# A change to a kernel

A Trainium2 kernel in raw Bass. Each change is traced through the code before it is run; then its result is given, and at the end why.

## The kernel

This version passes the check below. Parts that the changes do not touch are left out, as marked.

~~~python
from contextlib import ExitStack
import numpy as np
import concourse.bass as bass
from concourse import mybir
F32 = mybir.dt.float32
BF16 = mybir.dt.bfloat16
U32 = mybir.dt.uint32
ALU = mybir.AluOpType
ACT = mybir.ActivationFunctionType
AX = mybir.AxisListType
P = 128
B, S, D = 4, 256, 256
TOK = B * S
NT = TOK // P
QT = S // P
KD = D // P
H0, QL, KVL, DN, DR, DV = 16, 192, 64, 128, 64, 128
PAIRS = H0 // 2
UNITS = 2 * B
LATW = QL + KVL + 2 * DR
E0, TOPK0, F0, FS, CAP = 32, 4, 176, 704, 128
FH = F0 // 2
NF = -(-FS // P)
SETS = 2
EPP = 5
LOOPED = PAIRS - 2
TURNS = {(0, 0): 0, (1, 2): 1, (3, 1): 2, (4, 2): 3, (6, 1): 4}
GATES = {(0, 2): 0, (2, 1): 1, (4, 0): 2, (5, 2): 3, (7, 1): 4}
HIDDEN = {(0, 2): 0, (2, 1): 1, (4, 1): 2, (5, 2): 3, (7, 1): 4}
FIRST_ROWS, FIRST_GATE, FIRST_HIDDEN = (6, 1), (7, 1), (7, 1)
# ... lines 31 to 33 left out
NB = S // CHUNK
GROUPS = 8
HG = H1 // 2
F1, E1, R1 = 896, 8, 32
ER = E1 * R1
NF1 = F1 // P
CH = 512
BIG = 1e30
HUGE = 3e38
def columns(spec):
    at, out = 0, {}
    for name, n in spec:
        out[name] = (at, n)
        at += n
    return out, at
CF, CF_N = columns([("ident", P), ("q_even", S), ("q_odd", S), ("q_sin", S), ("k_cos", QT * DR), ("k_sin", QT * DR),
# ... lines 50 to 52 left out
CB, CB_N = columns([("ident", P), ("before", P), ("ones", P), ("causal", P)])
BC, BC_N = columns([("lat_w", QL + KVL), ("lat_b", QL + KVL), ("w_norm", D), ("o_norm", D1)])
SMALL = 2304
REGIONS = (SMALL, 4 * NT * D, 17920, 8448, 9728)
SB_COLS = CF_N + BC_N + NT * D + sum(REGIONS)
def tables():
    cf = np.zeros((P, CF_N), np.float32)
    cb = np.zeros((P, CB_N), np.float32)
    def put(name, a):
        at, n = CF[name]
        cf[:, at:at + n] = np.asarray(a, np.float32).reshape(P, n)
    def putb(name, a):
        at, n = CB[name]
        cb[:, at:at + n] = a
# ... lines 67 to 80 left out
    put("iota", np.tile(np.arange(E0), (P, 1)))
    inv1 = (1.0 / np.float32(10000.0) ** (np.arange(0, D1, 2).astype(np.float32) / np.float32(D1))).astype(np.float32)
# ... lines 83 to 88 left out
    def rows(a):
        return np.repeat(a.reshape(QT, P, 1, NB), H1, 2).transpose(1, 0, 2, 3)
# ... lines 91 to 93 left out
    put("later", np.tile(NB - 1 - np.arange(NB), (P, 1)))
# ... lines 95 to 97 left out
    put("slot_expert", np.tile(np.arange(ER) // R1, (P, 1)))
# ... lines 99 to 105 left out
def lay_out(a):
    f = {k: np.asarray(v) for k, v in a.items()}
    def tiles(w):
        return w.reshape(-1, P, w.shape[1]).transpose(1, 0, 2)
    def rep(*v):
        return np.tile(np.concatenate(v)[None, :], (P, 1))
    def swap(w):
        return np.concatenate([w[..., DR // 2:, :], w[..., :DR // 2, :]], -2)
# ... lines 114 to 146 left out
class Strip:
    def __init__(self, whole, at, n):
        self.whole, self.at, self.end = whole, at, at + n
    def take(self, *shape):
        n = int(np.prod(shape))
        assert self.at + n <= self.end, "the strip is full"
        ap = self.whole[:, self.at:self.at + n]
        self.at += n
        if len(shape) == 2:
            return ap.rearrange("p (a b) -> p a b", b=shape[1])
        if len(shape) == 3:
            return ap.rearrange("p (a b c) -> p a b c", b=shape[1], c=shape[2])
        return ap
    def take_b(self, *shape):
        n = int(np.prod(shape))
        ap = self.take(n // 2).bitcast(BF16)
        if len(shape) == 2:
            return ap.rearrange("p (a b) -> p a b", b=shape[1])
        if len(shape) == 3:
            return ap.rearrange("p (a b c) -> p a b c", b=shape[1], c=shape[2])
        return ap
def along(ap, *dims):
    for at, n in dims:
        ap = ap.unsqueeze(at)
        shape = list(ap.shape)
        shape[at] = n
        ap = ap.broadcast_to(shape)
    return ap
def at_least(eng, sem, n):
    if not isinstance(n, int) or n > 0:
        eng.wait_ge(sem, n)
def program(nc, t, y):
    ctx = ExitStack()
    with ctx:
        def sem(name):
            return ctx.enter_context(nc.semaphore(name))
        sb = ctx.enter_context(nc.sbuf_tensor("sb", [P, SB_COLS], F32))
        cb = ctx.enter_context(nc.sbuf_tensor("cb", [P, CB_N], BF16))
        bank = [ctx.enter_context(nc.psum_tensor(f"bank{i}", [P, 512], F32)) for i in range(8)]
        whole = Strip(sb, 0, SB_COLS)
        cf = whole.take(CF_N)
        rows = whole.take(BC_N)
        acc = whole.take(NT, D)
        small = whole.take(SMALL)
        region1 = whole.take(4 * NT * D)
        region2 = whole.take(17920)
        region3 = whole.take(8448)
        region4 = whole.take(9728)
        def strip(region):
            return Strip(region, 0, region.shape[1])
        def table(name, *shape):
            at, n = CF[name]
            ap = cf[:, at:at + n]
            if len(shape) == 2:
                return ap.rearrange("p (a b) -> p a b", b=shape[1])
            return ap
        def row(name):
            at, n = BC[name]
            return rows[:, at:at + n]
        def tableb(name):
            at, n = CB[name]
            return cb[:, at:at + n]
        ident, identb = table("ident"), tableb("ident")
        sm = Strip(small, 0, SMALL)
        stats = sm.take(NT, 6)
        mv = sm.take(NT, 2)
# ... lines 213 to 226 left out
        picked = strip(region1).take(NT * TOPK0, D)
        r2 = strip(region2)
        lat = r2.take(NT, LATW)
        w_lat = r2.take(KD, LATW)
# ... lines 231 to 235 left out
        zeros = small[:, SMALL - D:SMALL]
        r2 = strip(region2)
        qb = [r2.take(2, TOK) for _ in range(2)]
        q_tmp = r2.take(CH)
# ... lines 240 to 242 left out
        w_vo = r2.take(PAIRS, D)
        r3 = strip(region3)
        xe = r3.take(SETS, D)
        w_gu = [r3.take(KD, 2 * F0) for _ in range(SETS)]
        w_dn = [r3.take(2, D) for _ in range(SETS)]
        xeT = [r3.take(KD, P) for _ in range(2)]
        e_act, e_gu, e_hid = r3.take(2, 2, P), r3.take(2, 2, P), r3.take(2, 2, P)
        ye = r3.take(SETS, D)
        r4 = strip(region4)
        w_pair = [r4.take(2 * QL + 2 * 3 * KVL + 2 * D) for _ in range(2)]
# ... lines 253 to 269 left out
        logit1, expo1, prob1 = sm.take(NT, E1), sm.take(NT, E1), sm.take(NT, E1)
        max1, sum1, inv1 = sm.take(NT), sm.take(NT), sm.take(NT)
        top1, top1_at, chosen1 = sm.take(NT, 8), sm.take(NT, 8).bitcast(U32), sm.take(NT, 2)
        share = sm.take(NT, 2)
        bias_g = sm.take(2, QT, HG * NB)
        o_var, o_sd, o_inv = sm.take(NT, H1), sm.take(NT, H1), sm.take(NT, H1)
        assert sm.at <= SMALL - D
        r1 = strip(region1)
        x1T = r1.take(KD, TOK)
        qkT = r1.take(4, TOK)
        v_tok = r1.take(NT, D)
        r1 = Strip(region1, KD * TOK, 4 * TOK + NT * D)
        w2, a2, b2 = r1.take(NF1, D), r1.take(NF1, ER), r1.take(2, D)
        oT = r1.take(KD, TOK)
        xn1 = strip(region2).take(NT, D)
        r2 = strip(region2)
        am_first = [r2.take(2, TOK) for _ in range(2)]
        am_step = [r2.take(2, TOK) for _ in range(2)]
        phase = r2.at
        r2.take(NT * D)
        qk_tok = r2.take(NT, 2 * D)
        rope_tmp = r2.take(2, 2, 2 * D)
        kmean = r2.take(KD, B, H1 * NB)
        kblock = r2.take(KD, B * NB)
        r2 = Strip(region2, phase, NT * D)
        expert_of = [r2.take_b(NT, ER) for _ in range(2)]
        first_maskT = Strip(region2, phase + 7936, TOK).take_b(2, TOK)
        r2 = Strip(region2, phase, region2.shape[1] - phase)
        q_head = [r2.take(HG, S) for _ in range(2)]
        masked = r2.take(4, 3 * P)
        probs1 = r2.take(4, 3 * P)
        probs1T = r2.take(2, 3 * P)
        r2 = Strip(region2, phase, region2.shape[1] - phase)
        h_first = r2.take(NF1, CH)
        h_both = r2.take(NF1, CH)
        f_act, f_hid = r2.take(2, CH), r2.take(2, CH)
        squares = h_both.rearrange("p f n -> p (f n)")[:, 0:NT * D].rearrange("p (t h d) -> p (t h) d", h=H1, d=D1)
        r3 = strip(region3)
        w_qkvg = r3.take(KD, 3 * D + E1)
        w_o1, a13, w13 = r3.take(KD, D), r3.take(KD, 2 * ER), r3.take(KD, 2 * F1)
        rank = r3.take(NT, H1 * NB)
        share_rep = r3.take(4, P)
        r3 = strip(region3)
        am2, am2_tmp = r3.take(2, CH), r3.take(CH)
        r4 = strip(region4)
        b13 = r4.take(2, 2 * F1)
        second_maskT, step_maskT = r4.take_b(2, TOK), r4.take_b(2, TOK)
        shareT = r4.take(2, TOK)
        o_tok = r4.take(NT, D)
        r4 = strip(region4)
        score_blk = r4.take(NT * H1, NB)
        beats_first = [r4.take_b(QT * H1, NB - d) for d in range(1, NB)]
        beats_rest = [r4.take_b((NT - QT) * H1, NB - d) for d in range(1, NB)]
        assert r4.at <= 2 * 2 * F1
        buf = nc.dram_tensor("expert_in", [E0 * CAP, D], F32).ap()
        res = nc.dram_tensor("expert_out", [E0 * CAP, D], F32).ap()
        x_in = [sem(f"x_in{i}") for i in range(4)]
        cf_in, cb_in, rows_in, lat_in, route_in = (sem(n) for n in ("cf_in", "cb_in", "rows_in", "lat_in", "route_in"))
        up_in, down_in, zero_set, zero_in = (sem(n) for n in ("up_in", "down_in", "zero_set", "zero_in"))
        ln_stats, ln_mv, ln_var, ln_sd, ln_rstd = (sem(n) for n in ("ln_stats", "ln_mv", "ln_var", "ln_sd", "ln_rstd"))
        xn_done, ms_step, ms_var, ms_sd, ms_inv, x2_done = (
            sem(n) for n in ("xn_done", "ms_step", "ms_var", "ms_sd", "ms_inv", "x2_done"))
        acc_done = sem("acc_done")
        turned, turned_out = sem("turned"), sem("turned_out")
        lat_mm, lat_out, logit_mm = sem("lat_mm"), sem("lat_out"), sem("logit_mm")
        lat_st, lat_ag, lat_vr, lat_sdev, lat_rs, lat_norm, lat_scaled, lat_rope, lat_done = (
# ... lines 336 to 358 left out
        qkv_mm, rope_mul, rope_add, v_out, qkT_mm, qkT_out = (
            sem(n) for n in ("qkv_mm", "rope_mul", "rope_add", "v_out", "qkT_mm", "qkT_out"))
        kmean_set, kmean_done, blk_mm, blk_step = (sem(n) for n in ("kmean_set", "kmean_done", "blk_mm", "blk_step"))
        blk_beats, blk_count, rest_beats, rest_count = (
            sem(n) for n in ("blk_beats", "blk_count", "rest_beats", "rest_count"))
        r1_step, r1_sub, r1_exp, r1_own, r1_share = (sem(n) for n in ("r1_step", "r1_sub", "r1_exp", "r1_own", "r1_share"))
        fill_mm, fill_out, step_mask, low_rank = (sem(n) for n in ("fill_mm", "fill_out", "step_mask", "low_rank"))
        bl_q, bl_bias, bl_s, bl_min, bl_exp, bl_inv, bl_t, bl_tout, bl_v, bl_o = (
            sem(n) for n in ("bl_q", "bl_bias", "bl_s", "bl_min", "bl_exp", "bl_inv", "bl_t", "bl_tout", "bl_v", "bl_o"))
# ... lines 368 to 371 left out
        def fills():
            out = [("low", j, h, c) for j in range(2) for h in range(2) for c in range(TOK // CH)]
            out += [("mask", k, h, c) for k in range(2) for h in range(2) for c in range(TOK // CH)]
            return out + [("share", k, 0, c) for k in range(2) for c in range(TOK // CH)]
        def turn_bank(g):
            return g % 4 if g < 8 else (2 if g < 12 else 6) + g % 2
        def uses():
            out = [(0, 0)]
            for f in range(1, NF1):
                out += [(f, 0), (f - 1, 1)]
            return out + [(NF1 - 1, 1)]
        first_heads, rest_heads = slice(0, QT * H1), slice(QT * H1, NT * H1)
        def compare(eng, heads, beats, step):
            for d in range(1, NB):
                eng.tensor_tensor(beats[d - 1], score_blk[:, heads, 0:NB - d], score_blk[:, heads, d:NB], ALU.is_ge)\
                    .then_inc(step, 1)
        def count(eng, heads, beats, step, n):
            ranks = rank.rearrange("p t (h n) -> p (t h) n", n=NB)[:, heads, :]
            for d in range(1, NB):
                eng.tensor_tensor(ranks[:, :, d:NB], ranks[:, :, d:NB], beats[d - 1], ALU.add).then_inc(step, 1)
                eng.wait_ge(step, n + 2 * d - 1)
                eng.tensor_tensor(ranks[:, :, 0:NB - d], ranks[:, :, 0:NB - d], beats[d - 1], ALU.subtract)\
                    .then_inc(step, 1)
                eng.wait_ge(step, n + 2 * d)
        block = ctx.enter_context(nc.Block())
        @block.sync
        def _(sp):
# ... lines 399 to 408 left out
            def expert_gate_up(e, s):
                sp.dma_start(w_gu[s], t["w_gate_up"][bass.ds(e, 1)].rearrange("o p k n -> p (o k) n"))\
                    .then_inc(ew_in[s], 16)
            def expert_down(e, s):
                sp.dma_start(w_dn[s][0:FH], t["w_down"][bass.ds(e, 1)].rearrange("o p k n -> p (o k) n"))\
                    .then_inc(ed_in[s], 16)
            def expert_rows(e, s):
                sp.dma_start(xe[:, s, :], buf[bass.ds(e * CAP, CAP), :]).then_inc(eb_in[s], 16)
# ... lines 417 to 419 left out
            sp.wait_ge(zero_set, 1)
            sp.dma_start(buf.rearrange("(r p) d -> p r d", p=P), along(zeros, (1, E0))).then_inc(zero_in, 16)
            def pair_weights(p, i):
                half = [w_eff[i][:, k, :].rearrange("p (g c) -> p g c", g=2)[:, :, DR:3 * DR] for k in range(2)]
                rope = t["w_rope"][bass.ds(p, 1)].rearrange("o l g c -> l (o g) c")
                sp.dma_start(w_pair[i], t["w_pair"][bass.ds(p, 1)].rearrange("o p n -> p (o n)")).then_inc(pair_in[i], 16)
                sp.dma_start(half[0], rope[0:P]).then_inc(pair_in[i], 16)
                sp.dma_start(half[1][0:QL - P], rope[P:QL]).then_inc(pair_in[i], 16)
# ... lines 428 to 434 left out
            def next_experts(base, odd):
                for j in range(EPP):
                    e, s = base + j, (odd + j) % SETS
                    sp.wait_ge(ex_g, e + 1)
                    expert_rows(e + SETS, s)
                    expert_gate_up(e + SETS, s)
                    sp.wait_ge(ex_done, e + 1)
                    expert_down(e + SETS, s)
# ... lines 443 to 469 left out
        def _(pool):
# ... lines 471 to 499 left out
            pool.wait_ge(op_mm, NT)
            pool.memset(kmean, 0.0).then_inc(kmean_set, 1)
            for i in range(NT):
                pool.wait_ge(rope_mul, 3 * i + 3)
# ... lines 504 to 516 left out
        def _(act):
# ... lines 518 to 521 left out
            def turned_copy(g, dst):
                act.wait_ge(turned, g + 1)
                act.activation(dst[:, :, (g % 4) * 2 * P:(g % 4 + 1) * 2 * P],
                               bank[turn_bank(g)][:, :].rearrange("p (k n) -> p k n", k=KD), ACT.Copy)\
                    .then_inc(turned_out, 1)
# ... lines 527 to 544 left out
            def expert_tanh(e, s):
                act.wait_ge(ex_g, e + 1)
                act.activation(e_act[0:FH, s], bank[1][0:FH, 0:2 * P].rearrange("p (f n) -> p f n", f=2), ACT.Tanh,
                               scale=0.5).then_inc(ex_act, 1)
            def experts_in(u, base, odd, count=EPP):
                for place in range(3):
                    j = GATES.get((u, place), count)
                    if j < count:
                        expert_tanh(base + j + 1, (odd + j + 1) % 2)
            def unit(p, u):
                g = UNITS * p + u
                copy_probsT(act, g - 3, (u - 3) % 4)
                act.wait_ge(at_min, g + 1)
                at_least(act, at_t, g - 3)
                for q in range(QT):
                    act.activation(probs[:, u % 4, q, :], bank[3 + u % 2][:, q * S:(q + 1) * S], ACT.Exp, scale=-1.0,
                                   bias=row_min[:, u % 4, q:q + 1], accum_out=row_sum[:, u % 4, q:q + 1])\
                        .then_inc(at_exp, 1)
            def copy_probsT(act, g, slot):
                if isinstance(g, int) and g < 0:
                    return
                act.wait_ge(at_t, g + 1)
                at_least(act, at_pv, g - 1)
                act.activation(probsT[:, slot % 2], bank[5 + slot % 2][:, :].rearrange("p (a b) -> p a b", a=QT), ACT.Copy)\
                    .then_inc(at_tout, 1)
# ... lines 570 to 583 left out
            for i in range(NT):
                act.wait_ge(ln_mv, NT + i + 1)
                act.activation(sd[:, i:i + 1], mv[:, i, 1:2], ACT.Sqrt, bias=table("eps_norm")).then_inc(l1_sd, 1)
                if i in (3, 5, 7):
                    turned_copy(8 + (i - 3) // 2, x1T)
# ... lines 589 to 601 left out
            for n, (what, j, h, c) in enumerate(fills()):
                act.wait_ge(fill_mm, n + 1)
                cols = slice(c * CH, (c + 1) * CH)
                dst = {"low": am_step[j][:, h, cols], "mask": (first_maskT, second_maskT)[j][:, h, cols],
                       "share": shareT[:, j, cols]}[what]
                act.activation(dst, bank[4 + n % 4][:, :], ACT.Copy).then_inc(fill_out, 1)
            def unit1(g, u):
                copy_probs1T(g - 2, (u - 2) % HG)
                act.wait_ge(bl_min, 2 * g + 2)
                at_least(act, bl_t, g - 3)
                at_least(act, bl_inv, g - 3)
                for q, (a, b) in enumerate(((0, P), (P, 3 * P))):
                    act.activation(probs1[:, u % 4, a:b], masked[:, u % 4, a:b], ACT.Exp, scale=-1.0,
                                   bias=row_min[:, u % 4, q:q + 1], accum_out=row_sum[:, u % 4, q:q + 1])\
                        .then_inc(bl_exp, 1)
            def copy_probs1T(g, u):
                if isinstance(g, int) and g < 0:
                    return
                act.wait_ge(bl_t, g + 1)
                at_least(act, bl_v, g - 1)
                act.activation(probs1T[:, u % 2, :], bank[5 + u % 2][:, 0:3 * P], ACT.Copy).then_inc(bl_tout, 1)
# ... lines 623 to 647 left out
        def _(dve):
# ... lines 649 to 654 left out
            dve.wait_ge(ln_mv, NT)
            dve.tensor_scalar(var, mv[:, :, 1], 1e-5, None, ALU.add).then_inc(ln_var, 1)
            dve.wait_ge(ln_sd, 1)
            dve.reciprocal(rstd, sd).then_inc(ln_rstd, 1)
            dve.wait_ge(ln_rstd, 1)
            dve.tensor_tensor(ms, mv[:, :, 1], rstd, ALU.mult).then_inc(ms_step, 1)
            for i in range(NT):
# ... lines 662 to 666 left out
                if i == 1:
                    dve.wait_ge(ms_step, 2)
                    dve.tensor_scalar(ms, ms, 1e-6, None, ALU.add).then_inc(ms_var, 1)
            dve.wait_ge(ms_sd, 1)
            dve.reciprocal(rrms, sd2).then_inc(ms_inv, 1)
# ... lines 672 to 684 left out
            dve.wait_ge(lat_ag, 2 * NT)
            dve.tensor_scalar(lat_var, lat_mv[:, :, 1], 1e-5, None, ALU.add).then_inc(lat_vr, 1)
            scores = [bank[6 + i][:, :].rearrange("p (t n) -> p t n", t=4) for i in range(2)]
            for i in range(2):
                dve.wait_ge(logit_mm, 4 * i + 4)
                dve.tensor_reduce(route_max[:, 4 * i:4 * i + 4], scores[i][:, :, 0:E0], AX.X, ALU.max).then_inc(rt_max, 1)
            for i in range(2):
                dve.wait_ge(rt_max, i + 1)
                dve.tensor_tensor(logit[:, 4 * i:4 * i + 4, :], scores[i][:, :, 0:E0],
                                  along(route_max[:, 4 * i:4 * i + 4], (2, E0)), ALU.subtract).then_inc(rt_sub, 1)
                dve.tensor_copy(gate_z[:, 4 * i:4 * i + 4], scores[i][:, :, E0]).then_inc(rt_sub, 1)
            dve.wait_ge(lat_sdev, 1)
# ... lines 697 to 720 left out
            dve.tensor_reduce(route_sum, expo, AX.X, ALU.add).then_inc(rt_step, 1)
            dve.tensor_scalar(gate1, gate_e, 1.0, None, ALU.add).then_inc(rt_step, 1)
            dve.wait_ge(rt_step, 2)
            dve.reciprocal(route_inv, route_sum).then_inc(rt_step, 1)
            dve.reciprocal(gate, gate1).then_inc(rt_step, 1)
            dve.wait_ge(rt_step, 4)
            dve.tensor_tensor(prob, expo, along(route_inv, (2, E0)), ALU.mult).then_inc(rt_step, 1)
            dve.wait_ge(rt_step, 5)
            for i in range(NT):
# ... lines 730 to 751 left out
            pos = bank[6][:, 0:NT * E0].rearrange("p (t e) -> p t e", e=E0)
            dve.tensor_tensor(onehot, onehot, along(pos, (2, TOPK0)), ALU.mult).then_inc(rt_step, 1)
            n = 9 + 2 * NT
            dve.wait_ge(rt_step, n)
            dve.tensor_reduce(place4, flat, AX.X, ALU.add).then_inc(rt_step, 1)
            dve.wait_ge(rt_step, n + 1)
            dve.tensor_scalar(over, place4, CAP - 0.5, None, ALU.is_gt).then_inc(rt_step, 1)
            dve.tensor_scalar(clipped, place4, CAP - 1.0, None, ALU.min).then_inc(rt_step, 1)
            dve.wait_ge(rt_step, n + 3)
            dve.scalar_tensor_tensor(source_f, chosen_flat, float(CAP), clipped, ALU.mult, ALU.add).then_inc(rt_step, 1)
# ... lines 762 to 777 left out
            def rows_out(s):
                dve.tensor_copy(xeT[s], bank[1][:, 0:KD * P].rearrange("p (k n) -> p k n", k=KD)).then_inc(ex_tout, 1)
            def results_out(e, s, rows):
                dve.wait_ge(ex_done, e + 1)
                dve.wait_ge(ye_free, e + 1)
                dve.tensor_copy(ye[:, s, :], bank[1][:, KD * P:KD * P + D]).then_inc(ex_y, 1)
                if rows:
                    rows_out(1 - s)
            def hidden(e, s):
                dve.wait_ge(ex_act, e + 1)
                gate_up = bank[1][0:FH, :].rearrange("p (j f n) -> p j f n", j=2, f=2)
                dve.scalar_tensor_tensor(e_gu[0:FH, s], e_act[0:FH, s], 1.0, gate_up[:, 0], ALU.add, ALU.mult)\
                    .then_inc(ex_gu, 1)
                dve.wait_ge(ex_gu, e + 1)
                dve.scalar_tensor_tensor(e_hid[0:FH, s], e_gu[0:FH, s], 0.5, gate_up[:, 1], ALU.mult, ALU.mult)\
                    .then_inc(ex_h, 1)
            def experts_in(u, place, base, odd, count=EPP):
                j = TURNS.get((u, place), EPP)
                if j <= count and j < EPP:
                    results_out(base + j, (odd + j) % 2, j < count)
                j = HIDDEN.get((u, place), count)
                if j < count:
                    hidden(base + j + 1, (odd + j + 1) % 2)
            def effective_qk(p, i):
                dve.wait_ge(at_m, 2 * p + 1)
                at_least(dve, at_q, 6 * (p - 1))
                m = bank[0][:, :].rearrange("p (h k n) -> p h k n", h=2, k=2)
                for h, a in ((0, 0), (1, 3 * DR)):
                    dve.tensor_copy(w_eff[i][:, 0, a:a + DR], m[:, h, 0, 0:KVL])
                    ins = dve.tensor_copy(w_eff[i][0:QL - P, 1, a:a + DR], m[0:QL - P, h, 1, 0:KVL])
                ins.then_inc(at_eff, 1)
            def effective_vo(p, where):
                dve.wait_ge(at_m, 2 * p + 2)
                for h in range(2):
                    rows_h = slice(h * KVL, (h + 1) * KVL)
                    ins = dve.tensor_copy(w_vo[rows_h, bass.ds(p, 1), :], where[rows_h, h * D:(h + 1) * D].unsqueeze(1))
                ins.then_inc(at_eff, 1)
            def queries(p, m, i, where):
# ... lines 816 to 821 left out
                dve.tensor_tensor(dst.rearrange("p (b s) -> p b s", s=S),
                                  where[:, :].rearrange("p (b s) -> p b s", s=S),
                                  along(table(name), (1, CH // S)), ALU.mult).then_inc(at_qrope, 1)
                if j == 2:
                    dve.wait_ge(at_qrope, 6 * p + m + 1)
# ... lines 827 to 830 left out
            def minimum(g, u):
                dve.wait_ge(at_s, g + 1)
                at_least(dve, at_exp, 2 * g - 6)
                dve.tensor_reduce(row_min[:, u % 4, :], bank[3 + u % 2][:, :].rearrange("p (q n) -> p q n", q=QT),
                                  AX.X, ALU.min).then_inc(at_min, 1)
            def normalise(g, u):
                dve.wait_ge(at_exp, 2 * g + 2)
                dve.reciprocal(row_inv[:, u % 4, :], row_sum[:, u % 4, :]).then_inc(at_inv, 1)
                dve.wait_ge(at_inv, g + 1)
                for q in range(QT):
                    ins = dve.tensor_scalar(probs[:, u % 4, q, :], probs[:, u % 4, q, :], row_inv[:, u % 4, q:q + 1], None,
                                            ALU.mult)
                ins.then_inc(at_norm, 1)
            def context(g, p, u):
                dve.wait_ge(at_pv, g + 1)
                b, h = u // 2, u % 2
                dve.tensor_copy(ctxT[h * KVL:(h + 1) * KVL, bass.ds(p, 1), b * S:(b + 1) * S],
                                bank[2 + 5 * h][0:KVL, 0:S].unsqueeze(1)).then_inc(at_ctx, 1)
# ... lines 849 to 866 left out
            def first_expert(u, place):
                if (u, place) == FIRST_ROWS:
                    dve.wait_ge(ex_t, 1)
                    rows_out(0)
                if (u, place) == FIRST_HIDDEN:
                    hidden(0, 0)
# ... lines 873 to 882 left out
            G = PAIRS * UNITS
# ... lines 884 to 887 left out
            def normal1(i):
                dve.wait_ge(l1_sd, i + 1)
                dve.reciprocal(rstd[:, i:i + 1], sd[:, i:i + 1]).then_inc(ln_rstd, 1)
                dve.wait_ge(ln_rstd, i + 2)
                dve.tensor_scalar(xn1[:, i, :], acc[:, i, :], mv[:, i, 0:1], rstd[:, i:i + 1], ALU.subtract, ALU.mult)\
                    .then_inc(xn_done, 1)
# ... lines 894 to 911 left out
            for i in range(NT):
                dve.wait_ge(qkv_mm, i + 1)
                at_least(dve, rope_add, i - 1)
                src = bank[4 + 2 * (i % 2)][:, :].rearrange("p (h d) -> p h d", d=D1)
                cos_t = table("cos1", QT, D1)[:, i % QT, :]
                sin_t = table("sin1", QT, D1)[:, i % QT, :]
                by_cos = rope_tmp[:, i % 2, 0, :].rearrange("p (h d) -> p h d", d=D1)
                by_sin = rope_tmp[:, i % 2, 1, :].rearrange("p (h d) -> p h d", d=D1)
                half = D1 // 2
                dve.tensor_tensor(by_cos, src, along(cos_t, (1, 2 * H1)), ALU.mult).then_inc(rope_mul, 1)
                dve.tensor_tensor(by_sin[:, :, 0:half], src[:, :, half:D1], along(sin_t[:, 0:half], (1, 2 * H1)), ALU.mult)\
                    .then_inc(rope_mul, 1)
                dve.tensor_tensor(by_sin[:, :, half:D1], src[:, :, 0:half], along(sin_t[:, half:D1], (1, 2 * H1)), ALU.mult)\
                    .then_inc(rope_mul, 1)
            dve.wait_ge(v_out, NT)
            dve.tensor_reduce(max1, logit1, AX.X, ALU.max).then_inc(r1_step, 1)
            dve.wait_ge(r1_step, 1)
            dve.tensor_tensor(logit1, logit1, along(max1, (2, E1)), ALU.subtract).then_inc(r1_sub, 1)
            dve.wait_ge(qkT_out, NT)
            dve.tensor_reduce(kblock, qkT[:, 2:4, :].rearrange("p k (n c) -> p k n c", c=CHUNK), AX.X, ALU.add)\
                .then_inc(kmean_done, 1)
            dve.wait_ge(kmean_done, 1)
            dve.wait_ge(kmean_set, 1)
            for k in range(KD):
                for h in range(HG):
                    at = (k * HG + h) * NB
                    dve.tensor_scalar(kmean[:, k, :, at:at + NB], kblock[:, k, :].rearrange("p (b n) -> p b n", n=NB),
                                      table("head_mean")[:, h:h + 1], None, ALU.mult).then_inc(kmean_done, 1)
            dve.wait_ge(r1_exp, 1)
            dve.tensor_reduce(sum1, expo1, AX.X, ALU.add).then_inc(r1_step, 1)
            dve.wait_ge(r1_step, 2)
            dve.reciprocal(inv1, sum1).then_inc(r1_step, 1)
            dve.wait_ge(r1_step, 3)
            dve.tensor_tensor(prob1, expo1, along(inv1, (2, E1)), ALU.mult).then_inc(r1_step, 1)
            dve.wait_ge(r1_step, 4)
            for i in range(NT):
                dve.max(top1[:, i, :], prob1[:, i, :]).then_inc(r1_step, 1)
            for i in range(NT):
                dve.wait_ge(r1_step, 5 + i)
                dve.max_index(top1_at[:, i, :], top1[:, i, :], prob1[:, i, :]).then_inc(r1_step, 1)
            dve.wait_ge(r1_step, 4 + 2 * NT)
            dve.tensor_copy(chosen1, top1_at[:, :, 0:2]).then_inc(r1_step, 1)
            dve.tensor_tensor(sum1, top1[:, :, 0], top1[:, :, 1], ALU.add).then_inc(r1_step, 1)
            dve.wait_ge(r1_step, 6 + 2 * NT)
            dve.reciprocal(inv1, sum1).then_inc(r1_step, 1)
            g_b = score_blk.rearrange("p (b n) m -> p b (n m)", b=B)
            for i in range(2):
                dve.wait_ge(blk_mm, 4 * i + 4)
                dve.tensor_tensor(g_b[:, 2 * i:2 * i + 2, :], bank[i][:, :].rearrange("p (b n) -> p b n", b=2),
                                  along(table("keep"), (1, 2)), ALU.mult).then_inc(blk_step, 1)
            dve.tensor_copy(rank.rearrange("p t (h n) -> p (t h) n", n=NB), along(table("later"), (1, NT * H1))).then_inc(blk_step, 1)
            dve.wait_ge(blk_step, 2)
            dve.tensor_tensor(g_b, g_b, along(table("force"), (1, B)), ALU.add).then_inc(blk_step, 1)
            dve.wait_ge(blk_step, 4)
            compare(dve, rest_heads, beats_rest, rest_beats)
            compare(dve, first_heads, beats_first, blk_beats)
            for k in range(2):
                for i in range(NT):
                    dve.tensor_scalar(expert_of[k][:, i, :], table("slot_expert"), chosen1[:, i, k:k + 1], None,
                                      ALU.is_equal).then_inc(r1_own, 1)
            dve.wait_ge(r1_step, 7 + 2 * NT)
            dve.tensor_tensor(share, top1[:, :, 0:2], along(inv1, (2, 2)), ALU.mult).then_inc(r1_step, 1)
            dve.wait_ge(r1_step, 8 + 2 * NT)
            for n in range(2 * NT):
                k, i = n // NT, n % NT
                if n >= 4:
                    dve.wait_ge(fill_mm, 16 + n // 4)
                dve.tensor_scalar(share_rep[:, n % 4, :], table("ones"), share[:, i, k:k + 1], None, ALU.mult)\
                    .then_inc(r1_share, 1)
            dve.wait_ge(blk_beats, NB - 1)
            count(dve, first_heads, beats_first, blk_count, 0)
            def own_queries(G, b, k, u):
                at_least(dve, bl_s, HG * (G - 1))
                dve.tensor_scalar(q_head[k][:, u, :], qkT[:, k, bass.ds(b * S, S)], table("head_scale")[:, u:u + 1], None,
                                  ALU.mult).then_inc(bl_q, 1)
            def own_bias(G, b, k):
                at_least(dve, bl_min, 2 * HG * (G - 1))
                if not (isinstance(b, int) and b == 0):
                    dve.wait_ge(rest_count, 2 * (NB - 1))
                half = slice(k * HG * NB, (k + 1) * HG * NB)
                dve.tensor_scalar(bias_g[:, k], rank[:, bass.ds(QT * b, QT), half], TOPK1 - 0.5, BIG, ALU.is_gt, ALU.mult)\
                    .then_inc(bl_bias, 1)
                dve.wait_ge(bl_bias, 2 * G + 1)
                dve.tensor_tensor(bias_g[:, k], bias_g[:, k],
                                  table("future").rearrange("p (q n) -> p q n", q=QT)[:, :, half], ALU.max)\
                    .then_inc(bl_bias, 1)
            def masked_minimum(g, G, k, u, meanwhile):
                dve.wait_ge(bl_s, g + 1)
                dve.wait_ge(bl_bias, 2 * G + 2)
                at_least(dve, bl_exp, 2 * g - 6)
                meanwhile()
                for q, (a, b) in enumerate(((0, P), (P, 3 * P))):
                    n = (b - a) // CHUNK
                    dve.tensor_tensor_reduce(
                        masked[:, u % 4, a:b].rearrange("p (n c) -> p n c", c=CHUNK),
                        bank[3 + u % 2][:, a:b].rearrange("p (n c) -> p n c", c=CHUNK),
                        along(bias_g[:, k, q, u * NB:u * NB + n], (2, CHUNK)), 1.0, HUGE, ALU.add, ALU.min,
                        row_min[:, u % 4, q:q + 1]).then_inc(bl_min, 1)
            def inverse(g, u):
                dve.wait_ge(bl_exp, 2 * g + 2)
                at_least(dve, bl_o, g - 3)
                dve.reciprocal(row_inv[:, u % 4, :], row_sum[:, u % 4, :]).then_inc(bl_inv, 1)
            def head_out(g, b, k, u):
                dve.wait_ge(bl_v, g + 1)
                dve.wait_ge(bl_inv, g + 1)
                h = (k * HG + u) * D1
                dve.tensor_tensor(o_tok[:, bass.ds(QT * b, QT), h:h + D1],
                                  bank[2 + 5 * (u % 2)][:, 0:2 * P].rearrange("p (q n) -> p q n", q=QT)[:, :, u * D1:(u + 1) * D1],
                                  along(row_inv[:, u % 4, :], (2, D1)), ALU.mult).then_inc(bl_o, 1)
            def group(G, b, k, before, after):
                if after is not None:
                    own_bias(G + 1, after, 1 - k)
                for u in range(HG):
                    g = HG * G + u
                    masked_minimum(g, G, k, u, lambda: own_queries(G + 1, after, 1 - k, u) if after is not None else None)
                    if u >= 4:
                        head_out(g - 4, b, k, u - 4)
                    elif before is not None:
                        head_out(g - 4, before, 1 - k, u + 4)
                    if u >= 2 or before is not None:
                        inverse(g - 2, (u - 2) % HG)
            own_bias(0, 0, 0)
            for u in range(HG):
                own_queries(0, 0, 0, u)
            group(0, 0, 0, None, 0)
            with dve.Fori(0, GROUPS // 2 - 1) as i:
                group(2 * i + 1, i, 1, i, i + 1)
                group(2 * i + 2, i + 1, 0, i, i + 1)
            group(GROUPS - 1, B - 1, 1, B - 1, None)
            G = GROUPS * HG
            inverse(G - 2, HG - 2)
# ... lines 1043 to 1053 left out
            dve.wait_ge(on_step, 3)
            dve.tensor_tensor(o_heads, o_heads, along(o_inv_f, (2, D1)), ALU.mult).then_inc(on_step, 1)
            dve.wait_ge(on_step, 4)
            dve.tensor_tensor(o_heads, o_heads, along(row("o_norm"), (1, NT * H1)), ALU.mult).then_inc(on_done, 2)
            m = 0
            for c in range(TOK // CH):
# ... lines 1060 to 1090 left out
        def _(pe):
            def turn(g, src, ready):
                pe.wait_ge(ready, 2 * (g % 4) + 2)
                at_least(pe, turned_out, g - 3)
                for k in range(KD):
                    for i in range(2):
                        mm = pe.transpose(bank[g % 4][:, (2 * k + i) * P:(2 * k + i + 1) * P],
                                          src[:, 2 * (g % 4) + i, k * P:(k + 1) * P], ident)
                mm.then_inc(turned, 1)
# ... lines 1100 to 1119 left out
            def shared_up(u):
                f, c = u // 2, u % 2
                at_least(pe, sh_act, 2 * u - 2)
                for j in range(2):
                    for k in range(KD):
                        mm = pe.matmul(bank[2 * (u % 2) + j][:, :],
                                       sw_up[:, k, (j * NF + f) * P:(j * NF + f + 1) * P],
                                       x2T[:, k, c * CH:(c + 1) * CH], start=(k == 0), stop=(k == KD - 1))
                mm.then_inc(sh_mm, 1)
            def latents_turn(i):
                at_least(pe, latT_out, 2 * i - 2)
                dst = bank[4 + i % 2][:, :].rearrange("p (a n) -> p a n", a=4)
                pe.transpose(dst[:, 0, :], lat[:, i, 0:P], ident)
                pe.transpose(dst[:, 1, :], kv_tok[:, i, 0:2 * KVL], ident)
                pe.transpose(dst[:, 2, :], kv_tok[:, i, KVL:3 * KVL], ident)
                pe.transpose(dst[0:QL - P, 3, :], lat[:, i, P:QL], ident).then_inc(latT_mm, 1)
            pe.wait_ge(up_in, 16)
            for u in range(2 * NF):
# ... lines 1138 to 1161 left out
            def rows_turn(s, before):
                pe.wait_ge(eb_in[s], 16 * before + 16)
                for k in range(KD):
                    mm = pe.transpose(bank[1][:, k * P:(k + 1) * P], xe[:, s, k * P:(k + 1) * P], ident)
                return mm
            def gate_up(e, s, before):
                pe.wait_ge(ex_tout, e + 1)
                pe.wait_ge(ew_in[s], 16 * before + 16)
                for j in range(4):
                    for k in range(KD):
                        mm = pe.matmul(bank[1][0:FH, j * P:(j + 1) * P], w_gu[s][:, k, j * FH:(j + 1) * FH],
                                       xeT[s][:, k, :], start=(k == 0), stop=(k == KD - 1))
                mm.then_inc(ex_g, 1)
            def down(e, s, before):
                pe.wait_ge(ed_in[s], 16 * before + 16)
                for f in range(2):
                    mm = pe.matmul(bank[1][:, KD * P:KD * P + D], e_hid[0:FH, s, f, :], w_dn[s][0:FH, f, :],
                                   start=(f == 0), stop=(f == 1))
                mm.then_inc(ex_done, 1)
            def experts_in(u, place, base, before, odd, count=EPP):
                j = TURNS.get((u, place), EPP)
                if j <= count and j < EPP:
                    pe.wait_ge(ex_h, base + j + 1)
                    if j < count:
                        rows_turn((odd + j + 1) % 2, before + (odd + j + 1) // 2)
                    down(base + j, (odd + j) % 2, before + (odd + j) // 2)
                j = GATES.get((u, place), count)
                if j < count:
                    gate_up(base + j + 1, (odd + j + 1) % 2, before + (odd + j + 1) // 2)
            def first_expert(u, place):
                if (u, place) == FIRST_ROWS:
                    rows_turn(0, 0).then_inc(ex_t, 1)
                if (u, place) == FIRST_GATE:
                    gate_up(0, 0, 0)
            def merge_qk(p, i, turn_):
                pe.wait_ge(pair_in[i], 48 * turn_ + 48)
                at_least(pe, at_qrope, 6 * p)
                for h in range(2):
                    for k, n in ((0, P), (1, QL - P)):
                        mm = pe.matmul(bank[0][0:n, (2 * h + k) * P:(2 * h + k + 1) * P], w_q[i][:, h, k * P:k * P + n],
                                       w_vk[i][:, h, KVL:3 * KVL], start=True, stop=True)
                mm.then_inc(at_m, 1)
            def merge_vo(p, i, where):
                for h in range(2):
                    mm = pe.matmul(where[:, h * D:(h + 1) * D], w_vk[i][:, h, h * KVL:h * KVL + 2 * KVL], w_o[i][:, h, :],
                                   start=True, stop=True)
                mm.then_inc(at_m, 1)
            def project(p, m, i, where):
                c, part = m // 3, (2, 0, 1)[m % 3]
                for k in range(2):
                    mm = pe.matmul(where[:, :], w_eff[i][:, k, part * P:(part + 1) * P],
                                   qk[:, 3 * k, c * CH:(c + 1) * CH], start=(k == 0), stop=(k == 1))
                mm.then_inc(at_q, 1)
            def scores(g, p, u, i):
                b, h = u // 2, u % 2
                pe.wait_ge(at_qe, 4 * p + 2 * (b // 2) + 2)
                at_least(pe, at_exp, 2 * g - 2)
                for q in range(QT):
                    mm = pe.matmul(bank[3 + u % 2][:, q * S:(q + 1) * S],
                                   qb[i][:, h, b * S + q * P:b * S + (q + 1) * P], qk[:, 1 + h, b * S:(b + 1) * S],
                                   start=True, stop=True)
                mm.then_inc(at_s, 1)
            def probs_turn(g, u):
                pe.wait_ge(at_norm, g + 1)
                at_least(pe, at_tout, g - 1)
                dst = bank[5 + u % 2][:, :].rearrange("p (k n) -> p k n", k=QT)
                for k in range(QT):
                    for q in range(QT):
                        mm = pe.transpose(dst[:, k, q * P:(q + 1) * P], probs[:, u % 4, q, k * P:(k + 1) * P], ident)
                mm.then_inc(at_t, 1)
            def values(g, u):
                b, h = u // 2, u % 2
                pe.wait_ge(at_tout, g + 1)
                at_least(pe, at_ctx, g - 1)
                for k in range(QT):
                    mm = pe.matmul(bank[2 + 5 * h][0:KVL, 0:S], kv_tok[:, QT * b + k, 0:KVL],
                                   probsT[:, u % 2, k, :], start=(k == 0), stop=(k == QT - 1))
                mm.then_inc(at_pv, 1)
# ... lines 1240 to 1276 left out
            G = PAIRS * UNITS
# ... lines 1278 to 1282 left out
            def turn1(g, src, ready, n):
                pe.wait_ge(ready, n)
                at_least(pe, turned_out, g - 1)
                for k in range(KD):
                    for i in range(2):
                        mm = pe.transpose(bank[turn_bank(g)][:, (2 * k + i) * P:(2 * k + i + 1) * P],
                                          src[:, 2 * (g % 4) + i, k * P:(k + 1) * P], ident)
                mm.then_inc(turned, 1)
            for i in range(NT):
# ... lines 1292 to 1297 left out
                if i in (3, 5, 7):
                    g = 8 + (i - 3) // 2
                    turn1(g, xn1, xn_done, NT + 2 * (g % 4) + 2)
            pe.wait_ge(op_add, NT)
            pe.wait_ge(w3_in, 64)
            for i in range(NT):
                if i == 4:
                    turn1(11, xn1, xn_done, 2 * NT)
                pe.wait_ge(turned_out, 9 + i // 2)
                at_least(pe, rope_mul, 3 * (i - 1))
                at_least(pe, v_out, i - 1)
                for part, (a, b) in enumerate(((0, 2 * D), (2 * D, 3 * D + E1))):
                    for k in range(KD):
                        mm = pe.matmul(bank[4 + 2 * (i % 2) + part][:, 0:b - a], x1T[:, k, i * P:(i + 1) * P],
                                       w_qkvg[:, k, a:b], start=(k == 0), stop=(k == KD - 1))
                mm.then_inc(qkv_mm, 1)
            for i in range(NT):
                pe.wait_ge(rope_add, i + 1)
                at_least(pe, qkT_out, i - 3)
                for j in range(4):
                    mm = pe.transpose(bank[i % 4][:, j * P:(j + 1) * P], qk_tok[:, i, j * P:(j + 1) * P], ident)
                mm.then_inc(qkT_mm, 1)
            pe.wait_ge(rope_mul, 3 * NT)
            pe.wait_ge(v_out, NT)
            pe.wait_ge(kmean_done, 1 + KD * HG)
            for i in range(NT):
                for k in range(KD):
                    mm = pe.matmul(bank[i // 4][:, (i % 4) * P:(i % 4 + 1) * P], qkT[:, k, i * P:(i + 1) * P],
                                   kmean[:, k, i // QT, :], start=(k == 0), stop=(k == KD - 1))
                mm.then_inc(blk_mm, 1)
            for n, (what, j, h, c) in enumerate(fills()):
                at_least(pe, fill_out, n - 3)
                dst = bank[4 + n % 4]
                if what == "low":
                    for k in range(KD):
                        mm = pe.matmul(dst[:, :], a13[:, k, j * ER + h * P:j * ER + (h + 1) * P],
                                       x1T[:, k, c * CH:(c + 1) * CH], start=(k == 0), stop=(k == KD - 1))
                elif what == "mask":
                    pe.wait_ge(r1_own, NT * j + 4 * c + 4)
                    for i in range(4):
                        mm = pe.matmul(dst[:, i * P:(i + 1) * P], expert_of[j][:, 4 * c + i, h * P:(h + 1) * P], identb,
                                       start=True, stop=True)
                else:
                    pe.wait_ge(r1_share, 4 * (n - 16) + 4)
                    for i in range(4):
                        mm = pe.transpose(dst[:, i * P:(i + 1) * P], share_rep[:, i, :], ident)
                mm.then_inc(fill_mm, 1)
            def scores1(g, b, k, u):
                pe.wait_ge(bl_q, g + 1)
                at_least(pe, bl_min, 2 * g - 2)
                dst = bank[3 + u % 2]
                keys = qkT[:, 2 + k, bass.ds(b * S, S)]
                pe.matmul(dst[:, 0:P], q_head[k][:, u, 0:P], qkT[:, 2 + k, bass.ds(b * S, P)], start=True, stop=False,
                          skip_group_check=True)
                pe.matmul(dst[:, 0:P], identb, tableb("causal"), start=False, stop=True, skip_group_check=True)
                pe.matmul(dst[:, P:3 * P], q_head[k][:, u, P:S], keys, start=True, stop=False, skip_group_check=True)
                pe.matmul(dst[:, 2 * P:3 * P], identb, tableb("causal"), start=False, stop=True, skip_group_check=True)\
                    .then_inc(bl_s, 1)
            def probs1_turn(g, u):
                pe.wait_ge(bl_exp, 2 * g + 2)
                at_least(pe, bl_tout, g - 1)
                for j in range(3):
                    mm = pe.transpose(bank[5 + u % 2][:, j * P:(j + 1) * P], probs1[:, u % 4, j * P:(j + 1) * P], ident)
                mm.then_inc(bl_t, 1)
            def values1(g, b, k, u):
                pe.wait_ge(bl_tout, g + 1)
                at_least(pe, bl_o, g - 1)
                dst = bank[2 + 5 * (u % 2)]
                v = [v_tok[:, bass.ds(QT * b + j, 1), k * P:(k + 1) * P].rearrange("p o n -> p (o n)") for j in range(QT)]
                pe.matmul(dst[:, 0:P], probs1T[:, u % 2, 0:P], v[0], start=True, stop=True)
                pe.matmul(dst[:, P:2 * P], probs1T[:, u % 2, P:2 * P], v[0], start=True, stop=False)
                pe.matmul(dst[:, P:2 * P], probs1T[:, u % 2, 2 * P:3 * P], v[1], start=False, stop=True).then_inc(bl_v, 1)
            def group(G, b, k, before):
                for u in range(HG):
                    g = HG * G + u
                    scores1(g, b, k, u)
                    if u >= 2:
                        probs1_turn(g - 2, u - 2)
                    elif before is not None:
                        probs1_turn(g - 2, u + HG - 2)
                    if u >= 3:
                        values1(g - 3, b, k, u - 3)
                    elif before is not None:
                        values1(g - 3, before, 1 - k, u + HG - 3)
            pe.wait_ge(fill_out, len(fills()))
            group(0, 0, 0, None)
            with pe.Fori(0, GROUPS // 2 - 1) as i:
                group(2 * i + 1, i, 1, i)
                group(2 * i + 2, i + 1, 0, i)
            group(GROUPS - 1, B - 1, 1, B - 1)
            G = GROUPS * HG
# ... lines 1389 to 1393 left out
            def hidden1(f, c, m):
                at_least(pe, f_h, m)
                for j in range(2):
                    dst, a = bank[2 * (f % 3) + j], j * F1 + f * P
                    for k in range(KD):
                        pe.matmul(dst[:, :], w13[:, k, a:a + P], x1T[:, k, c * CH:(c + 1) * CH], start=(k == 0), stop=False,
                                  skip_group_check=True)
                    for h in range(2):
                        mm = pe.matmul(dst[:, :], b13[:, h, a:a + P], am_first[j][:, h, c * CH:(c + 1) * CH],
                                       start=False, stop=(h == 1), skip_group_check=True)
                mm.then_inc(f_mm, 1)
            def hidden2(f, c, m):
                pe.wait_ge(f_h, m)
                for j in range(2):
                    dst, a = bank[2 * (f % 3) + j], j * F1 + f * P
                    for h in range(2):
                        mm = pe.matmul(dst[:, :], b13[:, h, a:a + P], am_step[j][:, h, c * CH:(c + 1) * CH],
                                       start=False, stop=(h == 1), skip_group_check=True)
                mm.then_inc(f_mm, 1)
# ... lines 1413 to 1452 left out
def kernel(**inputs):
    import concourse.bacc as bacc
    from concourse.bass_utils import run_bass_kernel_spmd
    arrays = lay_out(inputs)
    nc = bacc.Bacc("TRN2", target_bir_lowering=False, num_devices=1)
    t = {name: nc.dram_tensor(f"in_{name}", a.shape, mybir.dt.from_np(a.dtype), kind="ExternalInput").ap()
         for name, a in arrays.items()}
    y = nc.dram_tensor("out", (TOK, D), F32, kind="ExternalOutput").ap()
    program(nc, t, y)
    r = run_bass_kernel_spmd(nc, [{f"in_{name}": a for name, a in arrays.items()}], core_ids=[0])
    return r.results[0]["out"].reshape(B, S, D)
~~~

## The check

Each version is built for the chip and then run in the instruction-level simulator with its race detector on. The run must end, and the outputs must be finite and agree with the reference within bounds. A version can fail by a data race, a semaphore race, a deadlock, NaN or inf, wrong values, a read of memory that it has not written, or a refusal by the build. The simulator fills memory that was never written with NaN and refuses most reads of bytes that still belong to an earlier tile.

## Change 1, to the kernel above

~~~diff
--- before.py
+++ after.py
@@ -291,8 +291,9 @@
         rope_tmp = r2.take(2, 2, 2 * D)
         kmean = r2.take(KD, B, H1 * NB)
         kblock = r2.take(KD, B * NB)
-        r2 = Strip(region2, phase, NT * D)
+        r2 = Strip(region2, phase + 2 * NT * D, NT * D)
         expert_of = [r2.take_b(NT, ER) for _ in range(2)]
+        share_rep = Strip(region2, phase + NT * D, 2 * NT * P).take(2 * NT, P)
         first_maskT = Strip(region2, phase + 7936, TOK).take_b(2, TOK)
         r2 = Strip(region2, phase, region2.shape[1] - phase)
         q_head = [r2.take(HG, S) for _ in range(2)]
@@ -308,7 +309,6 @@
         w_qkvg = r3.take(KD, 3 * D + E1)
         w_o1, a13, w13 = r3.take(KD, D), r3.take(KD, 2 * ER), r3.take(KD, 2 * F1)
         rank = r3.take(NT, H1 * NB)
-        share_rep = r3.take(4, P)
         r3 = strip(region3)
         am2, am2_tmp = r3.take(2, CH), r3.take(CH)
         r4 = strip(region4)
@@ -954,6 +954,17 @@
             dve.tensor_tensor(sum1, top1[:, :, 0], top1[:, :, 1], ALU.add).then_inc(r1_step, 1)
             dve.wait_ge(r1_step, 6 + 2 * NT)
             dve.reciprocal(inv1, sum1).then_inc(r1_step, 1)
+            for k in range(2):
+                for i in range(NT):
+                    dve.tensor_scalar(expert_of[k][:, i, :], table("slot_expert"), chosen1[:, i, k:k + 1], None,
+                                      ALU.is_equal).then_inc(r1_own, 1)
+            dve.wait_ge(r1_step, 7 + 2 * NT)
+            dve.tensor_tensor(share, top1[:, :, 0:2], along(inv1, (2, 2)), ALU.mult).then_inc(r1_step, 1)
+            dve.wait_ge(r1_step, 8 + 2 * NT)
+            for n in range(2 * NT):
+                k, i = n // NT, n % NT
+                dve.tensor_scalar(share_rep[:, n, :], table("ones"), share[:, i, k:k + 1], None, ALU.mult)\
+                    .then_inc(r1_share, 1)
             g_b = score_blk.rearrange("p (b n) m -> p b (n m)", b=B)
             for i in range(2):
                 dve.wait_ge(blk_mm, 4 * i + 4)
@@ -965,19 +976,6 @@
             dve.wait_ge(blk_step, 4)
             compare(dve, rest_heads, beats_rest, rest_beats)
             compare(dve, first_heads, beats_first, blk_beats)
-            for k in range(2):
-                for i in range(NT):
-                    dve.tensor_scalar(expert_of[k][:, i, :], table("slot_expert"), chosen1[:, i, k:k + 1], None,
-                                      ALU.is_equal).then_inc(r1_own, 1)
-            dve.wait_ge(r1_step, 7 + 2 * NT)
-            dve.tensor_tensor(share, top1[:, :, 0:2], along(inv1, (2, 2)), ALU.mult).then_inc(r1_step, 1)
-            dve.wait_ge(r1_step, 8 + 2 * NT)
-            for n in range(2 * NT):
-                k, i = n // NT, n % NT
-                if n >= 4:
-                    dve.wait_ge(fill_mm, 16 + n // 4)
-                dve.tensor_scalar(share_rep[:, n % 4, :], table("ones"), share[:, i, k:k + 1], None, ALU.mult)\
-                    .then_inc(r1_share, 1)
             dve.wait_ge(blk_beats, NB - 1)
             count(dve, first_heads, beats_first, blk_count, 0)
             def own_queries(G, b, k, u):
@@ -1319,13 +1317,14 @@
                 mm.then_inc(qkT_mm, 1)
             pe.wait_ge(rope_mul, 3 * NT)
             pe.wait_ge(v_out, NT)
-            pe.wait_ge(kmean_done, 1 + KD * HG)
-            for i in range(NT):
-                for k in range(KD):
-                    mm = pe.matmul(bank[i // 4][:, (i % 4) * P:(i % 4 + 1) * P], qkT[:, k, i * P:(i + 1) * P],
-                                   kmean[:, k, i // QT, :], start=(k == 0), stop=(k == KD - 1))
-                mm.then_inc(blk_mm, 1)
             for n, (what, j, h, c) in enumerate(fills()):
+                if n == 4:
+                    pe.wait_ge(kmean_done, 1 + KD * HG)
+                    for i in range(NT):
+                        for k in range(KD):
+                            mm = pe.matmul(bank[i // 4][:, (i % 4) * P:(i % 4 + 1) * P], qkT[:, k, i * P:(i + 1) * P],
+                                           kmean[:, k, i // QT, :], start=(k == 0), stop=(k == KD - 1))
+                        mm.then_inc(blk_mm, 1)
                 at_least(pe, fill_out, n - 3)
                 dst = bank[4 + n % 4]
                 if what == "low":
@@ -1340,7 +1339,7 @@
                 else:
                     pe.wait_ge(r1_share, 4 * (n - 16) + 4)
                     for i in range(4):
-                        mm = pe.transpose(dst[:, i * P:(i + 1) * P], share_rep[:, i, :], ident)
+                        mm = pe.transpose(dst[:, i * P:(i + 1) * P], share_rep[:, 4 * (n - 16) + i, :], ident)
                 mm.then_inc(fill_mm, 1)
             def scores1(g, b, k, u):
                 pe.wait_ge(bl_q, g + 1)
~~~

### Trace

1. Hunks in order.
 - Layout hunk 1: `expert_of` moves from `phase` to `phase + 2 * NT * D`. `share_rep` becomes `(2 * NT, P)` at `phase + NT * D`.
 - Layout hunk 2: the four-slot `share_rep` leaves region3.
 - DVE hunk 1: the `expert_of`, `share` and `share_rep` work (`r1_own`, `r1_step`, `r1_share`) is inserted before the `g_b` work.
 - DVE hunk 2: the old copy of that work is removed, with `dve.wait_ge(fill_mm, 16 + n // 4)`.
 - PE hunk 1: the `kmean_done` wait and the `blk_mm` matmuls (banks 0 and 1) move to just before fill 4.
 - PE hunk 2: the share transposes index `4 * (n - 16) + i`.

2. Column map of region2. The lines that define `CHUNK` and `H1` are left out. The `u >= 4` branch, the `kmean` row filling P columns, and `HG * D1 = P` fit H1 = 16, D1 = 16, HG = 8, NB = 8, CHUNK = 32.
 - `am_first` holds 0..4096 and `am_step` 4096..8192, so `phase` = 8192.
 - Relative to `phase`: unnamed 0..2048, `qk_tok` 2048..6144, `rope_tmp` 6144..8192, `kmean` 8192..9216, `kblock` 9216..9280.
 - Later names: `q_head[0]` 0..2048, `q_head[1]` 2048..4096, `masked` 4096..5632, `probs1` 5632..7168, `probs1T` 7168..7936, `first_maskT` 7936..8960.
 - New `share_rep` has 16 * 128 = 2048 columns, 2048..4096. New `expert_of` is two of 8 * 256 / 2 = 1024, 4096..6144. Both strips fill exactly and stay inside 17920.

3. Does either new buffer overwrite `qk_tok` too early? `share_rep` lies on tiles 0..3 and `expert_of` on tiles 4..7. The last reader is PE: `pe.transpose(bank[i % 4]..., qk_tok[:, i, ...])`, counted by `qkT_mm`. DVE passed `dve.wait_ge(qkT_out, NT)` before `kblock`, and `kblock` reads the copied `qkT`. The Pool writes of `qk_tok` precede those transposes through `pe.wait_ge(rope_add, i + 1)`. The chain Pool, PE, copy, DVE closes both the write and the read side.

4. Are the moved DVE operands ready? `r1_step` reaches 4 at `prob1`, 12 after the `max` ops, 20 after `max_index`, 21 at `chosen1`, 22 at `sum1`, 23 at `inv1`. The wait for `6 + 2 * NT` = 22 precedes the first read of `chosen1`. The wait for 23 precedes the read of `inv1`, and 24 covers `share` before it becomes a scalar operand. The Trainium skill's Vector engine page warns that a same-engine scalar operand is read stale without a semaphore; here `dve.wait_ge(r1_step, 8 + 2 * NT)` supplies it.

5. The removed wait on `fill_mm` did two jobs. Its first was to protect reuse of four `share_rep` slots. Now n = 0 writes slot 0, n = 8 slot 8 and n = 15 slot 15, each once. PE fill 16 reads 0..3 after `r1_share` 4, fill 17 reads 4..7 after 8, and fill 19 reads 12..15 after 16. No slot is reused, and the order k, i matches `("share", k, 0, c)`.

6. The second job: at n = 12 the old wait reached `fill_mm` 19, so mask fills 8..15 had finished with `expert_of` before `own_queries(0, 0, 0, u)` wrote `q_head[0]` over it. Does `q_head[0]` now hit live data? It occupies 0..2048, which neither moved buffer touches. The old `expert_of` write occupied exactly those columns earlier in DVE order, so older tenants were already finished by the waits that still precede it.

7. Does `q_head[1]` overwrite `share_rep` while PE reads it? Its first write is `own_queries(1, 0, 1, 0)`, called as `meanwhile()` after `dve.wait_ge(bl_s, g + 1)` with g = 0. `bl_s` becomes 1 only from `scores1`, and before `group(0, ...)` PE executes `pe.wait_ge(fill_out, len(fills()))`, a wait for 20. All share transposes and their copies are over. This also orders the DVE write against the earlier DVE write of the same bytes.

8. `masked` over `expert_of`: the first `tensor_tensor_reduce` follows the same `bl_s` wait, for all four slots. `probs1` 5632..6144 over `expert_of[1]`: the Exp on ScalarE waits `bl_min` 2, which follows that DVE work. For a middle trip, g = 12 writes slot 0 again, long after fill 15. These overlaps close.

9. PE fills 0..3 now run before the `kmean_done` wait. They write banks 4..7. Could the QKV results still be in use there? `pe.wait_ge(rope_mul, 3 * NT)` and `pe.wait_ge(v_out, NT)` stay ahead of the loop; the first covers banks 4 and 6, the second 5 and 7. `a13` follows `pe.wait_ge(w3_in, 64)`, and all of `x1T` follows `turned_out` 12 at i = 6.

10. Their copies write `am_step[0]` earlier than before. `xn1` ends at column 2048 of region2, below 4096. The attention-phase tenants are behind `pe.wait_ge(op_add, NT)`, and ScalarE cannot copy until `fill_mm` 1. The lines that show every such tenant are partly left out; the printed ones show no remaining reader.

11. The moved block at n = 4 reads `kmean` and `qkT`. `kmean_done` has 1 + 16 = 17 increments, and DVE makes the last 16 after waiting for `qkT_out` and `kmean_set`. Banks 0 and 1 held query/key transposes, copied by `qkT_out` 8, so that same wait releases them. Fills never use banks 0..3.

12. `first_maskT` 7936..8960 lies over `kmean`. Is the copy still behind the moved matmuls? Its first write is fill 8, after `fill_mm` 9. PE reaches fill 8 only after the block at n = 4, and the Trainium skill's TensorE page says matmuls start and finish in program order. A block placed after fill 9 would have been exposed; n = 4 is early enough. The `rope_tmp` part was released by the `rope_add` chain.

13. Can the new order deadlock? PE fills 0..3 have no positive `fill_out` requirement. The block at n = 4 needs only DVE work that comes before `r1_exp`. Fill 4 needs copy 0, fill 7 copy 3. Fill 8 needs `r1_own` 4 and fill 15 needs 16; DVE issues those without waiting for `blk_mm`. Share fills likewise need only DVE work before `blk_mm`. DVE then waits for `blk_mm` 4 and 8, which PE issued before fill 4. ScalarE's printed fill loop waits only for `fill_mm`. No cycle appears.

14. Do later counts survive? `r1_own` totals 16, `r1_share` 16, `blk_mm` 8, `fill_mm` 20, and each is still raised by one engine. Bank 0 is read after `blk_mm` 4 while PE may fill bank 1, and the next printed use of those banks is `hidden1`. `rank` keeps its offset because `share_rep` was taken after it. Operand types and engines are unchanged.

15. The riskiest new access is the reuse of `expert_of` and `share_rep` by `masked` and `q_head[1]` after the `fill_mm` wait was dropped. It is closed by `dve.wait_ge(bl_s, g + 1)` together with PE's `pe.wait_ge(fill_out, len(fills()))`. The `kmean` overlap is closed by the n = 4 position. No fault was found; the omitted SP and Pool lines leave a small uncertainty. The forecast is a pass.

Verdict before the run: it passes the check (chance of passing: 92 in 100).

### Result

The version passed the check.

## Why change 1 passed

A near version failed with a data race:

~~~text
RaceCondition: Single-core race (core 0)
WRITE(sb) without proper synchronization with prior op READ(sb) which is PE instruction #1417, but this WRITE is only synchronized with PE instructions through #1408.
Prior Instruction I-5758 :  PE Matmult wait:S[r1_own]>=4 out=[dt.float32@bank4_set:[[512, 128], [1, 128]]] in=[dt.bfloat16@cb_set:[[512, 128], [1, 128]], dt.bfloat16@sb_set+47890:[[103698, 128], [1, 128]]] start_tensor_calc=True stop_tensor_calc=True tile_size=(128, 128) tile_position=(0, 0) 
[cut]
~~~

From that version to this one:

~~~diff
--- before.py
+++ after.py
@@ -292,5 +292,5 @@
         kmean = r2.take(KD, B, H1 * NB)
         kblock = r2.take(KD, B * NB)
-        r2 = Strip(region2, phase, NT * D)
+        r2 = Strip(region2, phase + 2 * NT * D, NT * D)
         expert_of = [r2.take_b(NT, ER) for _ in range(2)]
         share_rep = Strip(region2, phase + NT * D, 2 * NT * P).take(2 * NT, P)
~~~

The change drops `dve.wait_ge(fill_mm, 16 + n // 4)`, which had kept DVE behind the mask fills before `own_queries(0, 0, 0, u)` writes `q_head[0]` at 0..2048 from `phase`. For those first calls, `at_least(dve, bl_s, HG * (G - 1))` gets a negative count and emits no wait. What keeps this right is `r2 = Strip(region2, phase + 2 * NT * D, NT * D)`: `expert_of` lies at 4096..6144, under `masked` and the start of `probs1`. Those are written only after `dve.wait_ge(bl_s, g + 1)`, and PE raises `bl_s` only after `pe.wait_ge(fill_out, len(fills()))`, a wait for 20.

The near version left `expert_of` at 0..2048. Its message names a PE read, bf16, waiting `S[r1_own]>=4`, into `bank4`: fill 8, the first mask fill. DVE's last PE wait before the first queries is `blk_mm` 8. Fills 4..7 issue 4 × 2 = 8 matmuls after that block, 1409 to 1416, so 1408 fits the block's last matmul and 1417 fill 8's first. The cut message does not name the writer; it is likely the `q_head[0]` write. The rule, a write over bytes needs proper synchronization with a prior read of them, is the message's, applied to the code.

On a chip. No chip run of this version is shown, and a pass in the simulator leaves that open.

The trace in hindsight. The forecast was right. Step 6 decided it: it gave the removed wait its second job, guarding `expert_of` from `q_head[0]`, and placed both moved buffers outside 0..2048. Steps 7 and 8 closed the new overlaps through `bl_s` and `fill_out` 20. Step 15 names `masked` and `q_head[1]` as the riskiest reuse; the near run shows that the placement in step 6 carried equal weight. Step 2 rested on inferred values of `H1`, `NB` and `CHUNK`, and steps 10 and 15 on left-out lines. The pass settles for the simulator that no hidden tenant of `am_step[0]` and no hidden SP or Pool line breaks the new order. A block placed after fill 9, as in step 12, was not run.

To carry over. When a slot-reuse wait is removed because a buffer now has a slot per item, find every other buffer whose readers that wait also covered, and check which later write to their bytes still follows those readers through another semaphore.
